# A change to a kernel

A Trainium2 kernel in raw Bass. Each change is traced through the code before it is run; then its result is given, and at the end why.

## The inputs

From the reference program:

~~~python
kernel_name = 'mk_cond_seq_d4_seqx_r4_861f84'
~~~

The reference program's inputs, by name, type and shape:

~~~text
x: float32 [2, 1024, 256]
cond_256: float32 [2, 64]
L0_cond_norm_w: float32 [256, 64]
L0_cond_up_w: float32 [2048, 256]
L0_cond_down_w: float32 [256, 1024]
L1_cond_Wd: float32 [128, 256]
L1_cond_bd: float32 [128]
L1_cond_Wu: float32 [256, 128]
L1_cond_bu: float32 [256]
L1_cond_Wdd: float32 [32768, 64]
L1_cond_bdd: float32 [32768]
L1_cond_Wdu: float32 [32768, 64]
L1_cond_bdu: float32 [32768]
L2_cond_attn_gamma_w: float32 [256, 64]
L2_cond_attn_beta_w: float32 [256, 64]
L2_cond_W_q: float32 [256, 256]
L2_cond_W_k: float32 [256, 256]
L2_cond_W_v: float32 [256, 256]
L2_cond_W_o: float32 [256, 256]
L2_cond_attn_alpha_w: float32 [256, 64]
L2_cond_ffn_gamma_w: float32 [256, 64]
L2_cond_ffn_beta_w: float32 [256, 64]
L2_cond_gate_w: float32 [1024, 256]
L2_cond_hidden_w: float32 [1024, 256]
L2_cond_out_w: float32 [256, 1024]
L2_cond_out_b: float32 [256]
L2_cond_ffn_alpha_w: float32 [256, 64]
L3_cond_weight: float32 [256]
L3_cond_bias: float32 [256]
L3_cond_lin_w: float32 [256, 64]
L3_cond_lin_b: float32 [256]
~~~

## The kernel

This version passes the check below. Parts that the changes do not touch are left out, as marked.

~~~python
import numpy as np
import concourse.bass as bass
from concourse import mybir
from contextlib import ExitStack
F32 = mybir.dt.float32
F32R = mybir.dt.float32r
BF16 = mybir.dt.bfloat16
ALU = mybir.AluOpType
ACT = mybir.ActivationFunctionType
AX = mybir.AxisListType
B, S, D, FF, C = 2, 1024, 256, 1024, 64
P = 128
KD = D // P
NT = B * S // P
TB = S // P
NG = NT // 4
W = 4 * P
NB = 128
FT = FF // P
HEADS, DH = 16, 16
HG = HEADS // 4
GRP = B * HG
HIDE = 12
# ... lines 24 to 27 left out
KB = 1024
TRIO = ((0, 0), (0, 1), (1, 0))
def build(nc, xT, x, condT, smallW, upT, downT, wddT, bddT, wdT, wuT, bduT, bd, bu,
          qkvT, woT, ghT, outT, outb, rows3, out):
    ctx = ExitStack()
    with ctx:
        def sem(name):
            return ctx.enter_context(nc.semaphore(name))
        base = 16 * KB + 128
        arena = ctx.enter_context(nc.sbuf_tensor("arena", [P, 207 * KB // 4 - 32], F32))
        def at(name, shape, dt, off):
            return nc.alloc_sbuf_tensor_at(name, shape, dt, offset=base + off)
        X = at("X", [P, NT, D], F32, 0)
        c0 = 16 * KB
# ... lines 42 to 44 left out
        identF = at("identF", [P, P], F32, c0 + 1280)
        identB = at("identB", [P, P], BF16, c0 + 1792)
        ones = at("ones", [P, P], F32, c0 + 2048)
        VEC = at("VEC", [P, 10, B], F32, c0 + 2560)
        alphaA = at("alphaA", [P, B, D], F32, c0 + 2688)
# ... lines 50 to 56 stand in the diff
        persist = c0 + 13312
# ... lines 58 to 63 stand in the diff
        wuH = at("wuH", [NB, B, D], F32R, l1off + 4 * KB)
        wuL = at("wuL", [NB, B, D], F32R, l1off + 6 * KB)
        QTS = at("QTS", [P, 2, FT, P], BF16, l1off)
        VS = at("VS", [P, 2, TB, P], F32, l1off)
        qkvoff = l1off + 8 * KB
        qkvH = at("qkvH", [P, KD, 3 * D], F32R, qkvoff)
        qkvL = at("qkvL", [P, KD, 3 * D], F32R, qkvoff + 6 * KB)
        dwn = at("dwn", [P, FT, D], BF16, qkvoff + 12 * KB)
        OA = at("OA", [P, NT, D], F32, qkvoff)
        Boff = qkvoff + 16 * KB
        upH = at("upH", [P, KD, 2 * FF], F32R, Boff)
# ... lines 75 to 80 stand in the diff
        XN = at("XN", [P, 4, D], F32, Boff + 14 * KB)
        A32 = at("A32", [P, KD, W], F32, Boff + 18 * KB)
        AH = at("AH", [P, KD, W], F32R, Boff + 22 * KB)
        AL = at("AL", [P, KD, W], F32R, Boff + 26 * KB)
        junk2 = at("junk2", [P, 2, D], F32, Boff + 30 * KB)
# ... lines 86 to 90 left out
        ooH = at("ooH", [P, FT, D], F32R, Coff)
        ooL = at("ooL", [P, FT, D], F32R, Coff + 8 * KB)
        Doff = Coff + 32 * KB
        ring = at("ring", [P, 3, 4 * W], F32, Doff)
        downRaw = at("downRaw", [P, FT, D], F32, Doff + 24 * KB)
# ... lines 96 to 104 stand in the diff
        Foff = Doff + 32 * KB
        XTR = at("XTR", [P, 2, KD, W], F32, Foff)
        HH = at("HH", [P, 2, KD, W], F32R, Foff + 8 * KB)
        HL = at("HL", [P, 2, KD, W], F32R, Foff + 16 * KB)
# ... lines 109 to 120 left out
        QS = [[at(f"QS{s}{p}", [P, S], F32R, stackoff[s] + 4 * KB * p) for p in range(2)] for s in range(3)]
        KS = [[at(f"KS{s}{p}", [P, S], F32R, stackoff[s] + 8 * KB + 4 * KB * p) for p in range(2)] for s in range(3)]
        SH = at("SH", [P, FT, W], F32R, Foff)
        SL = at("SL", [P, FT, W], F32R, Foff + 16 * KB)
# ... lines 125 to 131 left out
        OH = at("OH", [P, KD, W], F32R, Coff + 16 * KB)
        OL = at("OL", [P, KD, W], F32R, Coff + 20 * KB)
# ... lines 134 to 136 left out
        w3 = at("w3", [P, 3, D], F32, Goff)
        PS = ctx.enter_context(nc.psum_tensor("PS", [P, 8, W], F32))
        PSB = PS[:, 6, :].bitcast(BF16)
# ... lines 140 to 151 left out
        ld_cond, ld_small, ld_rows = sem("ld_cond"), sem("ld_small"), sem("ld_rows")
# ... lines 153 to 159 left out
        ld_w3 = sem("ld_w3")
# ... lines 161 to 163 left out
        vec_mm, vec_ready, condB_made, bc_mm, bc_read = (sem(n) for n in (
            "vec_mm", "vec_ready", "condB_made", "bc_mm", "bc_read"))
        tar_made, l3_made = sem("tar_made"), sem("l3_made")
# ... lines 167 to 169 left out
        u_mm, gelu_made, hid_made, qb_made, qt_mm, qt_read, y_mm, x1_made = (sem(n) for n in (
            "u_mm", "gelu_made", "hid_made", "qb_made", "qt_mm", "qt_read", "y_mm", "x1_made"))
        delta_mm, delta_read, l1w_ready, qkvw_ready, wo_ready = (sem(n) for n in (
            "delta_mm", "delta_read", "l1w_ready", "qkvw_ready", "wo_ready"))
        tx_mm, t1h_made, t1l_made, dn_mm, r32_made, rl_made, up1_mm, x2_made = (sem(n) for n in (
            "tx_mm", "t1h_made", "t1l_made", "dn_mm", "r32_made", "rl_made", "up1_mm", "x2_made"))
        ms2_made, rs2_made, xn_made, txn_mm, a_made, ah_made, al_made = (sem(n) for n in (
            "ms2_made", "rs2_made", "xn_made", "txn_mm", "a_made", "ah_made", "al_made"))
        qkv_mm, qh_made, qkv_read = sem("qkv_mm"), sem("qh_made"), sem("qkv_read")
        q_out = [sem(f"q_out{i}") for i in range(2)]
        v_out = [sem(f"v_out{i}") for i in range(2)]
# ... lines 181 to 184 left out
        s1_mm, s1_read, mx_made, mr_made = sem("s1_mm"), sem("s1_read"), sem("mx_made"), sem("mr_made")
        s2_mm, exp_made, pv_mm, o_read = (sem(n) for n in ("s2_mm", "exp_made", "pv_mm", "o_read"))
        gh_split, oo_split = sem("gh_split"), sem("oo_split")
        to_mm, oh_made, ol_made, acc_mm, acc_read = (sem(n) for n in (
            "to_mm", "oh_made", "ol_made", "acc_mm", "acc_read"))
        x3_made, ms3_made, rs3_made, xn5_made, txn5_mm, a5_made, a5h_made, a5l_made = (sem(n) for n in (
# ... lines 191 to 196 stand in the diff
        block = ctx.enter_context(nc.Block())
        def gblock(g):
            return g // HG, g % HG
        @block.sync
        def _(sp):
# ... lines 202 to 208 left out
            for s in range(4):
                sp.dma_start(RAW[:, s, :, :], upT[:, :, UPCOL[s]:UPCOL[s] + W]).then_inc(ld_up[s], 16)
# ... lines 211 to 218 stand in the diff
            sp.wait_ge(up_split, 4)
            sp.dma_start(qkvRaw[:, :, :], qkvT).then_inc(ld_qkv, 16)
            sp.dma_start(woRaw[:, :, :], woT).then_inc(ld_wo, 16)
            for t_, s_ in ((baseD, wdT), (biasD, bddT)):
                sp.dma_start(t_[:, :, :], s_).then_inc(ld_base, 16)
            for t_, s_ in ((baseU, wuT), (biasU, bduT)):
                sp.dma_start(t_[:, :], s_).then_inc(ld_base, 16)
            for t in range(3, 16):
                sp.wait_ge(delta_mm, t - 2)
                sp.dma_start(ring[:, t % 3, :], wddT[t, :, :]).then_inc(ld_ring[t % 3], 16)
                if t % 4 == 3 and 2 + t // 4 - 1 < NG + 1 and t // 4 >= 0:
                    c = 2 + t // 4
# ... lines 231 to 236 stand in the diff
                    sp.dma_start(deltas[m, :, j:32:4, :], E[32 * j:32 * j + 4, 8 * m:8 * m + 8, :]).then_inc(deltas_out, 16)
            sp.wait_ge(deltas_out, 8 * 16)
            sp.dma_start(dltD[:, :, :, :], deltas[0].rearrange("(h b) c w -> h b (c w)", h=2)
                         .rearrange("h b (p n) -> p h b n", p=P)).then_inc(deltas_in, 16)
# ... lines 241 to 254 stand in the diff
                for i in range(4):
                    a = 4 * g + i
# ... lines 257 to 265 stand in the diff
                    r = (4 * hg + h) * DH
                    for n, (qh, kh) in enumerate(((0, 0), (0, 1), (1, 0))):
                        o = 64 * (h % 2) + DH * n
                        for which, half, tiles in ((0, qh, QS), (1, kh, KS)):
                            sp.dma_start(tiles[g % 3][h // 2][o:o + DH, :].bitcast(F32),
                                         qkd[which, half, r:r + DH, b * S:(b + 1) * S]).then_inc(stack_in[g % 3], 16)
            def values(g):
                b, hg = gblock(g)
                sp.dma_start(VS[:, g % 2, :, :],
                             vd[hg, b * S:(b + 1) * S, :].rearrange("(t p) c -> p t c", p=P)).then_inc(v_in[g % 2], 16)
            def maxima(g):
                sp.dma_start(md[g], MR[:, g % 2, :, :].bitcast(F32)).then_inc(m_out[g % 2], 16)
                sp.wait_ge(m_out[g % 2], 16 * (g // 2 + 1))
                for h in range(4):
                    o = 64 * (h % 2) + 48
# ... lines 281 to 291 stand in the diff
            maxima(0)
            for g in range(GRP):
                if g + 1 < GRP:
                    sp.wait_ge(mr_made, g + 2)
                    maxima(g + 1)
                if g < 2:
# ... lines 298 to 303 stand in the diff
                if g + 2 < GRP:
                    sp.wait_ge(pv_mm, 16 * (g + 1))
                    values(g + 2)
            for a in range(NT):
# ... lines 308 to 312 left out
        def _(gp):
            count = [0]
            def link(ins):
                count[0] += 1
                ins.then_inc(gp_step, 1)
                gp.wait_ge(gp_step, count[0])
# ... lines 319 to 331 left out
            gp.wait_ge(x1_made, NT)
            gp.wait_ge(deltas_out, 8 * 16)
            for s in range(3):
                for p in range(2):
# ... lines 336 to 351 stand in the diff
                    gp.wait_ge(qkv_mm, 8 * NG)
                c = UPCOL[s]
                link(nc.gpsimd.tensor_copy(ghH[:, :, c:c + W], RAW[:, s, :, :]))
                nc.gpsimd.tensor_tensor(ghL[:, :, c:c + W], RAW[:, s, :, :], ghH[:, :, c:c + W],
                                        ALU.subtract).then_inc(gh_split, 1)
# ... lines 357 to 363 left out
            for s in range(NG + 2):
                if s >= 2:
# ... lines 366 to 369 left out
                    for i in range(4):
                        a = 4 * c + i
                        gp.wait_ge(ymul_made, a + 1)
                        nc.gpsimd.tensor_tensor(Y[:, a % 8, :], Y[:, a % 8, :], l3add[:, a // TB, :],
                                                ALU.add).then_inc(y_made, 1)
# ... lines 375 to 380 stand in the diff
                        n = FT * c + f
                        gp.wait_ge(sh_made, n + 1)
                        if c >= 1 and f == 0:
                            gp.wait_ge(acc_mm, ACC_FO(c - 1))
                        nc.gpsimd.tensor_tensor(SL[:, f, :], S32[:, n % 2, :], SH[:, f, :],
# ... lines 386 to 392 left out
        def _(act):
# ... lines 394 to 399 left out
            for t in range(NT + 1):
# ... lines 401 to 409 left out
                if t >= 1:
# ... lines 411 to 414 left out
                    nc.scalar.activation(QTS[:, v % 2, :, :].rearrange("p f n -> p (f n)"), PSB[:, 0:FF],
                                         ACT.Copy).then_inc(qt_read, 1)
# ... lines 417 to 423 stand in the diff
                        act.wait_ge(dn_mm, s)
                    nc.scalar.activation(T1H[:, :, :], PS[:, 0:2, :], ACT.Copy).then_inc(t1h_made, 1)
                if s >= 3:
                    for j in range(4):
                        m = 4 * (s - 3) + j
                        n = 8 * (s - 3) + j
                        act.wait_ge(qkv_mm, n + 1)
# ... lines 431 to 437 stand in the diff
                        act.wait_ge(x2_made, a // 2 + 1)
                        if a >= 2:
                            act.wait_ge(ms2_made, a - 1)
                        nc.scalar.activation(junk2[:, a % 2, :], X[:, a, :], ACT.Square,
                                             accum_out=ms2[:, a:a + 1]).then_inc(ms2_made, 1)
                    act.wait_ge(rs2_made, c + 1)
                    if c >= 1:
                        act.wait_ge(txn_mm, c)
# ... lines 446 to 464 stand in the diff
                    if I >= 3:
                        act.wait_ge(pv_mm, I - 2)
# ... lines 467 to 473 stand in the diff
            out_copy(2 * GRP - 1)
# ... lines 475 to 509 left out
        def _(dve):
            count = [0]
            def link(ins):
                count[0] += 1
                ins.then_inc(dve_step, 1)
                dve.wait_ge(dve_step, count[0])
# ... lines 516 to 560 left out
            for t in range(NT):
# ... lines 562 to 586 left out
                if t == 5:
                    dve.wait_ge(ld_base, 64)
                    nc.vector.scalar_tensor_tensor(baseD[:, :, :], biasD[:, :, :], 0.1, baseD[:, :, :], ALU.mult, ALU.add)
                    link(nc.vector.scalar_tensor_tensor(baseU[:, :], biasU[:, :], 0.1, baseU[:, :], ALU.mult, ALU.add))
# ... lines 591 to 596 stand in the diff
                link(nc.vector.scalar_tensor_tensor(dltU[:, b, :], dltU[:, b, :], 0.1, baseU[:, :], ALU.mult, ALU.add))
            split(wdH[:, :, :, :], wdL[:, :, :, :], dltD[:, :, :, :])
# ... lines 599 to 605 stand in the diff
                        dve.wait_ge(dn_mm, s)
                    nc.vector.tensor_tensor(T1L[:, :, :], PS[:, 0:2, :], T1H[:, :, :], ALU.subtract).then_inc(t1l_made, 1)
                if s >= 3:
# ... lines 609 to 614 left out
                    for i in range(4):
                        a, n = 4 * c + i, 8 * c + 4 + i
                        dve.wait_ge(qkv_mm, n + 1)
                        if a >= 2:
                            dve.wait_ge(v_out[a % 2], 16 * (a // 2))
                        nc.vector.tensor_copy(VP[:, a % 2, :, 0:DH], PS[:, 6 + n % 2, 0:D]
                                              .rearrange("p (h d) -> p h d", d=DH)).then_inc(qkv_read, 1)
# ... lines 622 to 627 stand in the diff
                if s < NG:
                    dve.wait_ge(dn_mm, s + 1)
                    link(nc.vector.tensor_scalar(R32[:, :], PS[:, 2, :], bdv[:, 0:1], 0.0, ALU.add, ALU.max))
                    if s >= 1:
# ... lines 632 to 676 stand in the diff
                unit[0] += 1
            def normalise(hf):
# ... lines 679 to 685 stand in the diff
                nc.vector.tensor_tensor(OA[:, t0:t0 + 4, 64 * hg:64 * hg + 64].rearrange("p c (h e) -> p c h e", h=4),
                                        o[:, :, :, 0:DH], RC[:, :, :].unsqueeze(3).broadcast_to([P, 4, 4, DH]),
# ... lines 688 to 706 stand in the diff
                        normalise((16 * g + i) // 8 - 1)
            normalise(2 * GRP - 1)
            s1_units = unit[0]
# ... lines 710 to 719 left out
            for s in range(NG + 2):
                if s < NG:
# ... lines 722 to 724 left out
                    nc.vector.tensor_tensor(OL[:, :, :], PS[:, 0:2, :], OH[:, :, :], ALU.subtract).then_inc(ol_made, 1)
                if s >= 2:
# ... lines 727 to 732 stand in the diff
                        nc.vector.bn_aggr(mv4[:, 2 * a:2 * a + 2], bn6[:, 6 * a:6 * a + 6]).then_inc(mv_made, 1)
# ... lines 734 to 763 left out
        def _(pe):
            def passes(dst, stationary, moving, first=True, last=True):
                for n, (a, b_) in enumerate(TRIO):
                    mm = nc.tensor.matmul(dst, stationary[a], moving[b_], start=(first and n == 0),
                                          stop=(last and n == 2))
                return mm
# ... lines 770 to 786 left out
            for t in range(NT + 1):
# ... lines 788 to 819 left out
                if t >= 1:
# ... lines 821 to 824 left out
                    if v >= 1:
                        pe.wait_ge(x1_made, v)
                    for f in range(FT):
# ... lines 828 to 835 stand in the diff
                        pe.wait_ge(hid_made, 2 * NT)
                    else:
                        pe.wait_ge(t1l_made, s)
                    for i in range(4):
                        for k in range(KD):
# ... lines 841 to 865 stand in the diff
                    for j in range(2):
                        if j == 0 and c >= 1:
                            pe.wait_ge(x2_made, 2 * c - 1)
# ... lines 869 to 888 stand in the diff
                    if s == 0:
                        pe.wait_ge(l1w_ready, 1)
                    else:
                        pe.wait_ge(x2_made, 2 * s)
                    for k in range(KD):
# ... lines 894 to 943 stand in the diff
                    I = 16 * g + i
                    qh, kt = i // 8, i % 8
# ... lines 946 to 958 stand in the diff
                    if i == 12 and g + 1 < GRP:
# ... lines 960 to 974 left out
            for s in range(NG + 2):
                if s < NG:
                    if s >= 1:
                        pe.wait_ge(a5_made, 2 * s)
                    for i in range(4):
                        for k in range(KD):
                            mm = nc.tensor.transpose(PS[:, k, P * i:P * i + P], OA[:, 4 * s + i, P * k:P * k + P], identF[:, :])
                    mm.then_inc(to_mm, 1)
                if s >= 2:
                    c = s - 2
                    pe.wait_ge(sl_made, FT * c + FT)
                    if c == 0:
                        pe.wait_ge(oo_split, 2)
                    for j in range(2):
                        bank = acc_bank()
# ... lines 990 to 998 stand in the diff
                    for j in range(2):
                        bank = acc_bank()
                        for i in (2 * j, 2 * j + 1):
                            dst = PS[:, bank, D * (i % 2):D * (i % 2) + D]
                            ts = slice(P * i, P * i + P)
                            for k in range(KD):
                                mm = passes(dst, (OH[:, k, ts], OL[:, k, ts]), (woH[:, k, :], woL[:, k, :]), k == 0, k == KD - 1)
                        mm.then_inc(acc_mm, 1)
                if 1 <= s <= NG:
# ... lines 1008 to 1011 left out
                    for f in range(FT):
# ... lines 1013 to 1015 left out
                        for vg in range(2):
                            ws = slice(FF * vg + P * f, FF * vg + P * f + P)
                            for k in range(KD):
                                mm = passes(PS[:, 3 + 2 * vg + n % 2, :], (ghH[:, k, ws], ghL[:, k, ws]),
                                            (A5H[:, k, :], A5L[:, k, :]), k == 0, k == KD - 1)
                        mm.then_inc(gh_mm, 1)
                if s < NG:
                    pe.wait_ge(xn5_made, 4 * s + 4)
                    pe.wait_ge(ol_made, s + 1)
                    for i in range(4):
# ... lines 1026 to 1031 stand in the diff
def ACC_FO(c):
    return 2 * min(c + 2, NG) + 2 * (c + 1)
def kernel(**inputs):
# ... lines 1035 to 1038 left out
    def rows(w, k):
# ... lines 1040 to 1077 left out
~~~

## The check

Each version is built for the chip and then run in the instruction-level simulator with its race detector on. The run must end, and the outputs must be finite and agree with the reference within bounds. A version can fail by a data race, a semaphore race, a deadlock, NaN or inf, wrong values, a read of memory that it has not written, or a refusal by the build. The simulator fills memory that was never written with NaN and refuses most reads of bytes that still belong to an earlier tile. The race detector takes semaphore waits and drains, with what follows from them, as order. Queue order serves between TensorE's matmuls and transposes, except in the row-tile case below; on another engine it does not order a compute instruction's write after an earlier compute instruction's read, whatever the distance. It also counts as data races, when nothing orders them, two engines on one PSUM bank and 32-partition quadrant, reads included; two matmuls from different row tiles of one tiling mode into one bank and quadrant; and two Pool instructions in which different Q7 cores both read or both write the same 16 partitions, the cores being counted from each operand's start partition. A wait on an engine's compute instruction covers its earlier compute instructions. Most reads of SBUF or PSUM bytes last written under another tensor's name are refused, padding included.

## Change 1, to the kernel above

~~~diff
--- before.py
+++ after.py
@@ -50,7 +50,8 @@
         alphaF = at("alphaF", [P, B, D], F32, c0 + 4736)
         l3mul = at("l3mul", [P, D], F32, c0 + 6784)
         l3add = at("l3add", [P, B, D], F32, c0 + 7808)
-        rowsB = at("rowsB", [1, 2, D], F32, c0 + 9856)
+        buB = at("buB", [P, D], F32, c0 + 9856)
+        outbB = at("outbB", [P, D], F32, c0 + 10880)
         bdv = at("bdv", [NB, 1], F32, c0 + 11904)
         st = at("st", [P, 160], F32, c0 + 11936)
         st2 = at("st2", [P, 160], F32, c0 + 12576)
@@ -58,6 +59,7 @@
         woH = at("woH", [P, KD, D], F32R, persist)
         woL = at("woL", [P, KD, D], F32R, persist + 2 * KB)
         QB = at("QB", [P, 2, FF], BF16, persist + 4 * KB)
+        abF = at("abF", [P, B, D], F32, persist + 4 * KB)
         l1off = persist + 8 * KB
         wdH = at("wdH", [P, KD, B, NB], F32R, l1off)
         wdL = at("wdL", [P, KD, B, NB], F32R, l1off + 2 * KB)
@@ -75,6 +77,7 @@
         upL = at("upL", [P, KD, 2 * FF], F32R, Boff + 16 * KB)
         T1H = at("T1H", [P, KD, W], F32R, Boff)
         T1L = at("T1L", [P, KD, W], F32R, Boff + 4 * KB)
+        QF = at("QF", [P, 2, W], F32, Boff)
         R32 = at("R32", [NB, W], F32, Boff + 8 * KB)
         RH = at("RH", [NB, W], F32R, Boff + 10 * KB)
         RL = at("RL", [NB, W], F32R, Boff + 12 * KB)
@@ -96,9 +99,8 @@
         PT = at("PT", [P, HIDE, W], F32, Doff)
         OTS = at("OTS", [P, 2, W], F32, Doff + 24 * KB)
         MR = at("MR", [32, 2, 2, P], F32R, Doff + 28 * KB)
-        MP = at("MP", [P, 2, 64], F32, Doff + 30 * KB)
         NM = at("NM", [32, P], F32, Doff + 31 * KB)
-        MX = at("MX", [P, 2, 32], F32, Doff + 30 * KB + 512)
+        MX = at("MX", [P, 2, 32], F32, Doff + 30 * KB)
         RC = at("RC", [P, 4, 4], F32, Doff + 30 * KB + 768)
         QE = at("QE", [P, 2, 2, W], F32R, Doff)
         VP = at("VP", [P, 2, HEADS, 32], F32, Doff + 8 * KB)
@@ -191,6 +193,7 @@
             "x3_made", "ms3_made", "rs3_made", "xn5_made", "txn5_mm", "a5_made", "a5h_made", "a5l_made"))
         gh_mm, silu_made, s32_made, sh_made, sl_made = (sem(n) for n in (
             "gh_mm", "silu_made", "s32_made", "sh_made", "sl_made"))
+        xb_made, xb5_made, ab_made, ql_made = (sem(n) for n in ("xb_made", "xb5_made", "ab_made", "ql_made"))
         mv_made, rs4_made, ymul_made, y_made = sem("mv_made"), sem("rs4_made"), sem("ymul_made"), sem("y_made")
         y_out = [sem(f"y_out{i}") for i in range(8)]
         up_w = (upH, upL)
@@ -211,8 +214,8 @@
             for c in range(NG):
                 sp.dma_start(X[:, 4 * c:4 * c + 4, :], x[:, 4 * c:4 * c + 4, :]).then_inc(ld_x[c], 16)
             sp.dma_start(downRaw[:, :, :], downT).then_inc(ld_down, 16)
-            sp.dma_start(rowsB[:, 0, :], bu).then_inc(ld_rows, 16)
-            sp.dma_start(rowsB[:, 1, :], outb).then_inc(ld_rows, 16)
+            for t_, s_ in ((buB, bu), (outbB, outb)):
+                sp.dma_start(t_[:, :], s_.partition_broadcast(P).rearrange("p a n -> p (a n)")).then_inc(ld_rows, 16)
             sp.dma_start(bdv[:, :], bd).then_inc(ld_rows, 16)
             for t in range(3):
                 sp.dma_start(ring[:, t, :], wddT[t, :, :]).then_inc(ld_ring[t], 16)
@@ -231,6 +234,10 @@
                     if c < NG:
                         sp.wait_ge(xt_split, c - 1)
                         sp.dma_start(XTR[:, c % 2, :, :], xT[:, :, c * W:(c + 1) * W]).then_inc(ld_xt[c % 2], 16)
+            sp.wait_ge(qkvw_ready, 1)
+            for i in range(3):
+                sp.dma_start(w3[:, i, :], rows3[i:i + 1, :].partition_broadcast(P)
+                             .rearrange("p a n -> p (a n)")).then_inc(ld_w3, 16)
             for m in range(2):
                 sp.wait_ge(delta_read, 8 * m + 8)
                 for j in range(4):
@@ -241,14 +248,12 @@
             for h in range(2):
                 sp.dma_start(dltU[64 * h:64 * h + 64, :, :], deltas[1, 2 * h:2 * h + 2, :, :]
                              .rearrange("b c w -> b (c w)").rearrange("b (p n) -> p b n", p=64)).then_inc(deltas_in, 16)
-            sp.wait_ge(qkvw_ready, 1)
-            for i in range(3):
-                sp.dma_start(w3[:, i, :], rows3[i:i + 1, :].partition_broadcast(P)
-                             .rearrange("p a n -> p (a n)")).then_inc(ld_w3, 16)
-            for g in range(NG):
+            def store(g):
                 for j in range(4):
                     m = 4 * g + j
                     sp.wait_ge(qkv_read, 8 * g + j + 1)
+                    if g >= NG // 2:
+                        sp.wait_ge(ql_made, m - 2 * NG + 1)
                     for hl in range(2):
                         sp.dma_start(qkd[j // 2, hl, P * (j % 2):P * (j % 2) + P, g * W:(g + 1) * W],
                                      QE[:, m % 2, hl, :].bitcast(F32)).then_inc(q_out[m % 2], 16)
@@ -257,9 +262,10 @@
                     sp.wait_ge(qkv_read, 8 * g + 4 + i + 1)
                     sp.dma_start(vd[:, P * a:P * a + P, :].rearrange("g p c -> p g c"),
                                  VP[:, a % 2, :, :].rearrange("p (g h) c -> p g (h c)", g=HG)).then_inc(v_out[a % 2], 16)
-            for s in range(2):
-                sp.wait_ge(q_out[s], 32 * 2 * NG)
-                sp.wait_ge(v_out[s], 16 * NT // 2)
+            def stored(g):
+                for s in range(2):
+                    sp.wait_ge(q_out[s], 32 * 2 * (g + 1))
+                    sp.wait_ge(v_out[s], 32 * (g + 1))
             def stacks(g):
                 b, hg = gblock(g)
                 for h in range(4):
@@ -281,11 +287,19 @@
                     sp.dma_start(QS[g % 3][h // 2][o:o + 2, :].rearrange("p (t n) -> p t n", n=P).bitcast(F32),
                                  md[g, 8 * h:8 * h + 8].rearrange("t l n -> l t n")).then_inc(m_in[g % 2], 16)
             sp.wait_ge(consts_made, 3)
-            for g in range(3):
+            for g in range(NG // 2):
+                store(g)
+            stored(NG // 2 - 1)
+            stacks(0)
+            sp.wait_ge(up1_mm, 2 * NG)
+            values(0)
+            for g in (1, 2):
                 stacks(g)
-                if g < 2:
-                    values(g)
+            values(1)
+            for g in range(NG // 2, NG):
+                store(g)
             sp.wait_ge(l3_made, 1)
+            sp.wait_ge(l1w_ready, 1)
             for s in range(4):
                 sp.dma_start(RAW[:, s, :, :], ghT[:, :, UPCOL[s]:UPCOL[s] + W]).then_inc(ld_gh[s], 16)
             sp.wait_ge(mr_made, 1)
@@ -298,6 +312,8 @@
                     sp.wait_ge(gh_split, 2 * g + 2)
                     sp.dma_start(RAW[:, g, :, :].rearrange("p k n -> p (k n)"),
                                  outT[:, 4 * g:4 * g + 4, :].rearrange("p k n -> p (k n)")).then_inc(ld_oo[g], 16)
+                if g == 0:
+                    stored(NG - 1)
                 if g + 3 < GRP:
                     sp.wait_ge(s2_mm, 64 * (g + 1))
                     stacks(g + 3)
@@ -336,16 +352,32 @@
                     for h in range(2):
                         link(nc.gpsimd.memset(KS[s][p][64 * h + 32:64 * h + 64, :].bitcast(F32), 1.0))
             gp.nop().then_inc(consts_made, 1)
-            for s in range(NG + 2):
-                if s >= 1 and s - 1 < NG:
+            gp.wait_ge(ld_rows, 48)
+            gp.wait_ge(bc_read, 3)
+            for b in range(B):
+                nc.gpsimd.tensor_tensor(abF[:, b, :], alphaF[:, b, :], outbB[:, :], ALU.mult).then_inc(ab_made, 1)
+            def a_low(c):
+                gp.wait_ge(ah_made, c + 1)
+                if c >= 1:
+                    gp.wait_ge(qkv_mm, 8 * c)
+                nc.gpsimd.tensor_tensor(AL[:, :, :], A32[:, :, :], AH[:, :, :], ALU.subtract).then_inc(al_made, 1)
+            for s in range(NG + 1):
+                if s >= 1:
                     c = s - 1
                     gp.wait_ge(ms2_made, 4 * c + 4)
                     rstd(rs2[:, 4 * c:4 * c + 4], ms2[:, 4 * c:4 * c + 4], 1.0 / D, EPS).then_inc(rs2_made, 1)
-                if s >= 2 and s - 2 < NG:
-                    gp.wait_ge(ah_made, s - 1)
-                    if s >= 3:
-                        gp.wait_ge(qkv_mm, 8 * (s - 2))
-                    nc.gpsimd.tensor_tensor(AL[:, :, :], A32[:, :, :], AH[:, :, :], ALU.subtract).then_inc(al_made, 1)
+                if s < NG:
+                    gp.wait_ge(tx_mm, s + 1)
+                    nc.gpsimd.tensor_tensor(X[:, 4 * s:4 * s + 4, :], X[:, 4 * s:4 * s + 4, :],
+                                            buB[:, :].unsqueeze(1).broadcast_to([P, 4, D]), ALU.add).then_inc(xb_made, 1)
+                if s >= 2:
+                    a_low(s - 2)
+            for m in range(2 * NG, 4 * NG):
+                if m == 3 * NG:
+                    a_low(NG - 1)
+                gp.wait_ge(qkv_read, 8 * (m // 4) + m % 4 + 1)
+                nc.gpsimd.tensor_tensor(QE[:, m % 2, 1, :], QF[:, m % 2, :], QE[:, m % 2, 0, :],
+                                        ALU.subtract).then_inc(ql_made, 1)
             for s in range(4):
                 gp.wait_ge(ld_gh[s], 16)
                 if s == 0:
@@ -375,6 +407,10 @@
                 if s < NG:
                     gp.wait_ge(ms3_made, 4 * s + 4)
                     rstd(rs3[:, 4 * s:4 * s + 4], ms3[:, 4 * s:4 * s + 4], 1.0 / D, EPS).then_inc(rs3_made, 1)
+                    gp.wait_ge(xn5_made, 4 * s + 4)
+                    gp.wait_ge(ab_made, 2)
+                    nc.gpsimd.tensor_tensor(X[:, 4 * s:4 * s + 4, :], X[:, 4 * s:4 * s + 4, :],
+                                            abF[:, s // 2:s // 2 + 1, :].broadcast_to([P, 4, D]), ALU.add).then_inc(xb5_made, 1)
                 if 1 <= s <= NG:
                     c = s - 1
                     for f in range(FT):
@@ -417,7 +453,17 @@
                 if t < NT:
                     act.wait_ge(delta_mm, t + 1)
                     nc.scalar.activation(E[:, t, :], PS[:, 4 + t % 2, :], ACT.Copy).then_inc(delta_read, 1)
-            for s in range(NG + 3):
+            act.wait_ge(tar_made, 1)
+            nc.scalar.activation(l3add[:, :, :], l3add[:, :, :], ACT.Tanh).then_inc(tar_made, 1)
+            def affine(c):
+                b = c // 2
+                act.wait_ge(txn_mm, c + 1)
+                if c >= 1:
+                    act.wait_ge(al_made, c)
+                for k in range(KD):
+                    nc.scalar.activation(A32[:, k, :], PS[:, 4 + k, :], ACT.Identity,
+                                         scale=VEC[:, 2 + k, b:b + 1], bias=VEC[:, 4 + k, b:b + 1]).then_inc(a_made, 1)
+            for s in range(NG + 1):
                 if s < NG:
                     act.wait_ge(tx_mm, s + 1)
                     if s >= 1:
@@ -431,7 +477,7 @@
                         if m >= 2:
                             act.wait_ge(q_out[m % 2], 32 * (m // 2))
                         nc.scalar.activation(QE[:, m % 2, 0, :], PS[:, 6 + n % 2, :], ACT.Copy).then_inc(qh_made, 1)
-                if s >= 1 and s - 1 < NG:
+                if s >= 1:
                     c = s - 1
                     for i in range(4):
                         a = 4 * c + i
@@ -446,19 +492,27 @@
                     for i in range(4):
                         a = 4 * c + i
                         nc.scalar.activation(XN[:, i, :], X[:, a, :], ACT.Copy, scale=rs2[:, a:a + 1]).then_inc(xn_made, 1)
-                if s >= 2 and s - 2 < NG:
-                    c, b = s - 2, (s - 2) // 2
-                    act.wait_ge(txn_mm, c + 1)
-                    if c >= 1:
-                        act.wait_ge(al_made, c)
-                    for k in range(KD):
-                        nc.scalar.activation(A32[:, k, :], PS[:, 4 + k, :], ACT.Identity,
-                                             scale=VEC[:, 2 + k, b:b + 1], bias=VEC[:, 4 + k, b:b + 1]).then_inc(a_made, 1)
-            act.wait_ge(tar_made, 1)
-            nc.scalar.activation(l3add[:, :, :], l3add[:, :, :], ACT.Tanh).then_inc(tar_made, 1)
+                if s >= 2:
+                    affine(s - 2)
+            affine(NG - 1)
+            act.wait_ge(dn_mm, NG)
+            for c in range(NG // 2, NG):
+                for j in range(8):
+                    n = 8 * c + j
+                    act.wait_ge(qkv_mm, n + 1)
+                    if j < 4:
+                        m = 4 * c + j
+                        act.wait_ge(q_out[m % 2], 32 * (m // 2))
+                        nc.scalar.activation(QE[:, m % 2, 0, :], PS[:, 6 + n % 2, :], ACT.Copy).then_inc(qh_made, 1)
+                        nc.scalar.activation(QF[:, m % 2, :], PS[:, 6 + n % 2, :], ACT.Copy).then_inc(qkv_read, 1)
+                    else:
+                        a = 4 * c + j - 4
+                        act.wait_ge(v_out[a % 2], 16 * (a // 2))
+                        nc.scalar.activation(VP[:, a % 2, :, 0:DH], PS[:, 6 + n % 2, 0:D]
+                                             .rearrange("p (h d) -> p h d", d=DH), ACT.Copy).then_inc(qkv_read, 1)
             def out_copy(hf):
                 act.wait_ge(pv_mm, 8 * (hf + 1))
-                nc.scalar.activation(OTS[:, hf % 2, :], PS[:, 6 + hf % 2, :], ACT.Copy).then_inc(o_read, 1)
+                nc.scalar.activation(OTS[:, hf % 2, :], PS[:, 7, :], ACT.Copy).then_inc(o_read, 1)
             for g in range(GRP):
                 for i in range(16):
                     I = 16 * g + i
@@ -467,7 +521,7 @@
                     for h in range(4):
                         e = 4 * I + h
                         act.wait_ge(s2_mm, e + 1)
-                        nc.scalar.activation(PT[:, e % HIDE, :], PS[:, 3 + e % 3, :], ACT.Exp,
+                        nc.scalar.activation(PT[:, e % HIDE, :], PS[:, 4 + e % 3, :], ACT.Exp,
                                              scale=0.25).then_inc(exp_made, 1)
                     if i % 8 == 0 and I >= 8:
                         out_copy(I // 8 - 1)
@@ -591,6 +645,17 @@
                 if t >= 1:
                     x1(t - 1)
             x1(NT - 1)
+            dve.wait_ge(ld_w3, 48)
+            nc.vector.tensor_tensor(l3mul[:, :], w3[:, 0, :], w3[:, 0, :], ALU.mult)
+            for b in range(B):
+                last = nc.vector.tensor_tensor(l3add[:, b, :], l3add[:, b, :], w3[:, 2, :], ALU.add)
+            last.then_inc(tar_made, 1)
+            dve.wait_ge(tar_made, 2)
+            for b in range(B):
+                link(nc.vector.tensor_tensor(l3add[:, b, :], l3add[:, b, :], w3[:, 1, :], ALU.add))
+                link(nc.vector.tensor_tensor(l3add[:, b, :], l3add[:, b, :], w3[:, 0, :], ALU.mult))
+                last = nc.vector.tensor_tensor(l3add[:, b, :], l3add[:, b, :], w3[:, 1, :], ALU.add)
+            last.then_inc(l3_made, 1)
             dve.wait_ge(deltas_in, 48)
             for b in range(B):
                 nc.vector.scalar_tensor_tensor(dltD[:, :, b, :], dltD[:, :, b, :], 0.1, baseD[:, :, :], ALU.mult, ALU.add)
@@ -599,7 +664,12 @@
             split(wuH[:, :, :], wuL[:, :, :], dltU[:, :, :]).then_inc(l1w_ready, 1)
             for s in range(2):
                 link(nc.vector.memset(VP[:, s, :, :], 1.0))
-            for s in range(NG + 3):
+            def a_high(c):
+                dve.wait_ge(a_made, 2 * c + 2)
+                if c >= 1:
+                    dve.wait_ge(qkv_mm, 8 * c)
+                nc.vector.tensor_copy(AH[:, :, :], A32[:, :, :]).then_inc(ah_made, 1)
+            for s in range(NG + 1):
                 if s < NG:
                     dve.wait_ge(t1h_made, s + 1)
                     if s >= 1:
@@ -622,6 +692,8 @@
                 if s >= 1 and s - 1 < NG:
                     for j in range(2):
                         a = 4 * (s - 1) + 2 * j
+                        if j == 0:
+                            dve.wait_ge(xb_made, s)
                         dve.wait_ge(up1_mm, a // 2 + 1)
                         nc.vector.tensor_tensor(X[:, a:a + 2, :], PS[:, 3 - j, :].rearrange("p (a d) -> p a d", a=2),
                                                 X[:, a:a + 2, :], ALU.add).then_inc(x2_made, 1)
@@ -632,45 +704,23 @@
                         dve.wait_ge(up1_mm, 2 * s)
                     split(RH[:, :], RL[:, :], R32[:, :]).then_inc(rl_made, 1)
                     dve.wait_ge(rl_made, s + 1)
-                if s >= 2 and s - 2 < NG:
-                    c = s - 2
-                    dve.wait_ge(a_made, 2 * c + 2)
-                    if c >= 1:
-                        dve.wait_ge(qkv_mm, 8 * c)
-                    nc.vector.tensor_copy(AH[:, :, :], A32[:, :, :]).then_inc(ah_made, 1)
-            dve.wait_ge(ld_w3, 48)
-            nc.vector.tensor_tensor(l3mul[:, :], w3[:, 0, :], w3[:, 0, :], ALU.mult)
-            for b in range(B):
-                last = nc.vector.tensor_tensor(l3add[:, b, :], l3add[:, b, :], w3[:, 2, :], ALU.add)
-            last.then_inc(tar_made, 1)
-            dve.wait_ge(tar_made, 2)
-            for b in range(B):
-                link(nc.vector.tensor_tensor(l3add[:, b, :], l3add[:, b, :], w3[:, 1, :], ALU.add))
-                link(nc.vector.tensor_tensor(l3add[:, b, :], l3add[:, b, :], w3[:, 0, :], ALU.mult))
-                last = nc.vector.tensor_tensor(l3add[:, b, :], l3add[:, b, :], w3[:, 1, :], ALU.add)
-            last.then_inc(l3_made, 1)
+                if s >= 2:
+                    a_high(s - 2)
             unit = [0]
-            def max_pair(R):
+            def max_unit(R):
                 g, r = R // 32, R % 32
-                p, qt, kh = r // 16, (r // 2) % 8, r % 2
+                c = 8 * (2 * (r // 16) + r % 2) + (r // 2) % 8
                 if r == 0 and g >= 2:
-                    dve.wait_ge(mx_made, g - 1)
-                for j in range(2):
-                    c = 32 * kh + 8 * (2 * p + j) + qt
-                    dve.wait_ge(s1_mm, unit[0] + 1)
-                    nc.vector.tensor_reduce(MP[:, g % 2, c:c + 1], PS[:, unit[0] % 3, :], AX.X,
-                                            ALU.max).then_inc(s1_read, 1)
-                    unit[0] += 1
-            def combine(g, units_done):
-                dve.wait_ge(s1_read, units_done)
-                if g >= 2:
                     dve.wait_ge(mr_made, g - 1)
-                nc.vector.tensor_tensor(MX[:, g % 2, :], MP[:, g % 2, 0:32], MP[:, g % 2, 32:64], ALU.max).then_inc(mx_made, 1)
+                k = 2 * (unit[0] % 2)
+                dve.wait_ge(s1_mm, unit[0] + 1)
+                nc.vector.tensor_reduce(MX[:, g % 2, c:c + 1], PS[:, k:k + 2, :], AX.XY, ALU.max).then_inc(s1_read, 1)
+                unit[0] += 1
             def neg_max(g):
                 dve.wait_ge(s1_mm, unit[0] + 1)
                 if g >= 2:
                     dve.wait_ge(m_out[g % 2], 16 * (g // 2))
-                link(nc.vector.tensor_scalar(NM[:, :], PS[0:32, unit[0] % 3, 0:P], -1.0, None, ALU.mult))
+                link(nc.vector.tensor_scalar(NM[:, :], PS[0:32, 2 * (unit[0] % 2), 0:P], -1.0, None, ALU.mult))
                 nc.vector.tensor_copy(MR[:, g % 2, 0, :], NM[:, :]).then_inc(s1_read, 1)
                 dve.wait_ge(s1_read, unit[0] + 1)
                 nc.vector.tensor_tensor(MR[:, g % 2, 1, :], NM[:, :], MR[:, g % 2, 0, :], ALU.subtract).then_inc(mr_made, 1)
@@ -679,7 +729,7 @@
                 g, qh = hf // 2, hf % 2
                 b, hg = gblock(g)
                 dve.wait_ge(s1_mm, unit[0] + 1)
-                o = PS[:, unit[0] % 3, :].rearrange("p (c h e) -> p c h e", c=4, h=4)
+                o = PS[:, 2 * (unit[0] % 2), :].rearrange("p (c h e) -> p c h e", c=4, h=4)
                 dve.wait_ge(s1_read, unit[0])
                 link(nc.vector.reciprocal(RC[:, :, :], o[:, :, :, DH]))
                 t0 = TB * b + 4 * qh
@@ -688,19 +738,17 @@
                                         ALU.mult).then_inc(s1_read, 1)
                 unit[0] += 1
             for R in range(32 + LEAD):
-                if R == 32:
-                    combine(0, unit[0])
-                max_pair(R)
+                max_unit(R)
+                if R == 8:
+                    a_high(NG - 1)
                 if R == 33:
                     neg_max(0)
             for g in range(GRP):
                 for i in range(16):
                     for p in range(2):
                         R = 32 * (g + 1) + LEAD + 2 * i + p
-                        if i == 12 and p == 0 and g + 1 < GRP:
-                            combine(g + 1, unit[0])
                         if R < 32 * GRP:
-                            max_pair(R)
+                            max_unit(R)
                     if i == 12 and g + 1 < GRP:
                         neg_max(g + 1)
                     if i % 8 == 2 and 16 * g + i >= 8:
@@ -727,6 +775,8 @@
                     c = s - 2
                     for i in range(4):
                         a = 4 * c + i
+                        if i == 0:
+                            dve.wait_ge(xb5_made, c + 1)
                         if i % 2 == 0:
                             link(residual(a, alphaF))
                         link(nc.vector.bn_stats(bn6[:, 6 * a:6 * a + 6], X[:, a, :]))
@@ -828,8 +878,36 @@
                         mm = nc.tensor.matmul(PS[:, 7, D * (v % 2):D * (v % 2) + D], QTS[:, v % 2, f, :], dwn[:, f, :],
                                               start=(f == 0), stop=(f == FT - 1))
                     mm.then_inc(y_mm, 1)
-            pe.wait_ge(ld_rows, 48)
-            for s in range(NG + 3):
+            def project(c, j):
+                n = 8 * c + j
+                if j == 0:
+                    pe.wait_ge(al_made, c + 1)
+                if n == 0:
+                    pe.wait_ge(qkvw_ready, 1)
+                    pe.wait_ge(x1_made, NT)
+                if n >= 2:
+                    pe.wait_ge(qkv_read, n - 1)
+                for k in range(KD):
+                    if j < 4:
+                        ws = slice(P * j, P * j + P)
+                        mm = passes(PS[:, 6 + n % 2, :], (qkvH[:, k, ws], qkvL[:, k, ws]),
+                                    (AH[:, k, :], AL[:, k, :]), k == 0, k == KD - 1)
+                    else:
+                        ts = slice(P * (j - 4), P * (j - 4) + P)
+                        mm = passes(PS[:, 6 + n % 2, 0:D], (AH[:, k, ts], AL[:, k, ts]),
+                                    (qkvH[:, k, 2 * D:3 * D], qkvL[:, k, 2 * D:3 * D]), k == 0, k == KD - 1)
+                mm.then_inc(qkv_mm, 1)
+            def turn_normed(c):
+                pe.wait_ge(xn_made, 4 * c + 4)
+                if c == 0:
+                    pe.wait_ge(delta_read, 16)
+                else:
+                    pe.wait_ge(a_made, 2 * c)
+                for i in range(4):
+                    for k in range(KD):
+                        mm = nc.tensor.transpose(PS[:, 4 + k, P * i:P * i + P], XN[:, i, P * k:P * k + P], identF[:, :])
+                mm.then_inc(txn_mm, 1)
+            for s in range(NG + 1):
                 if s < NG:
                     pe.wait_ge(x1_made, 4 * s + 4)
                     if s == 0:
@@ -841,25 +919,8 @@
                             mm = nc.tensor.transpose(PS[:, k, P * i:P * i + P], X[:, 4 * s + i, P * k:P * k + P], identF[:, :])
                     mm.then_inc(tx_mm, 1)
                 if s >= 3:
-                    c = s - 3
-                    pe.wait_ge(al_made, c + 1)
-                    if c == 0:
-                        pe.wait_ge(qkvw_ready, 1)
-                        pe.wait_ge(x1_made, NT)
                     for j in range(8):
-                        n = 8 * c + j
-                        if n >= 2:
-                            pe.wait_ge(qkv_read, n - 1)
-                        for k in range(KD):
-                            if j < 4:
-                                ws = slice(P * j, P * j + P)
-                                mm = passes(PS[:, 6 + n % 2, :], (qkvH[:, k, ws], qkvL[:, k, ws]),
-                                            (AH[:, k, :], AL[:, k, :]), k == 0, k == KD - 1)
-                            else:
-                                ts = slice(P * (j - 4), P * (j - 4) + P)
-                                mm = passes(PS[:, 6 + n % 2, 0:D], (AH[:, k, ts], AL[:, k, ts]),
-                                            (qkvH[:, k, 2 * D:3 * D], qkvL[:, k, 2 * D:3 * D]), k == 0, k == KD - 1)
-                        mm.then_inc(qkv_mm, 1)
+                        project(s - 3, j)
                 if s >= 1 and s - 1 < NG:
                     c, b = s - 1, (s - 1) // 2
                     pe.wait_ge(rl_made, c + 1)
@@ -869,20 +930,10 @@
                         for i in (2 * j, 2 * j + 1):
                             ts = slice(P * i, P * i + P)
                             dst = PS[:, 3 - j, D * (i % 2):D * (i % 2) + D]
-                            nc.tensor.matmul(dst, ones[0:1, :], rowsB[:, 0, :], start=True, stop=False)
-                            mm = passes(dst, (RH[:, ts], RL[:, ts]), (wuH[:, b, :], wuL[:, b, :]), False, True)
+                            mm = passes(dst, (RH[:, ts], RL[:, ts]), (wuH[:, b, :], wuL[:, b, :]))
                         mm.then_inc(up1_mm, 1)
-                if s >= 2 and s - 2 < NG:
-                    c = s - 2
-                    pe.wait_ge(xn_made, 4 * c + 4)
-                    if c == 0:
-                        pe.wait_ge(delta_read, 16)
-                    else:
-                        pe.wait_ge(a_made, 2 * c)
-                    for i in range(4):
-                        for k in range(KD):
-                            mm = nc.tensor.transpose(PS[:, 4 + k, P * i:P * i + P], XN[:, i, P * k:P * k + P], identF[:, :])
-                    mm.then_inc(txn_mm, 1)
+                if s >= 2:
+                    turn_normed(s - 2)
                 if s < NG:
                     b = s // 2
                     pe.wait_ge(t1l_made, s + 1)
@@ -894,50 +945,60 @@
                         mm = passes(PS[:, 2, :], (wdH[:, k, b, :], wdL[:, k, b, :]), (T1H[:, k, :], T1L[:, k, :]),
                                     k == 0, k == KD - 1)
                     mm.then_inc(dn_mm, 1)
-            unit = [0]
-            def ring_free():
-                if unit[0] >= 3:
-                    pe.wait_ge(s1_read, unit[0] - 2)
-            def max_pair(R):
+            unit, group_end = [0], []
+            def slot_free():
+                if unit[0] >= 2:
+                    pe.wait_ge(s1_read, unit[0] - 1)
+                unit[0] += 1
+                return 2 * ((unit[0] - 1) % 2)
+            def max_unit(R):
                 g, r = R // 32, R % 32
-                p, qt, kh = r // 16, (r // 2) % 8, r % 2
+                p, qt, j = r // 16, (r // 2) % 8, r % 2
                 if r == 0:
                     pe.wait_ge(stack_in[g % 3], 384 * (g // 3 + 1))
-                for j in range(2):
-                    ring_free()
-                    rows = slice(64 * j, 64 * j + 48)
-                    nc.tensor.matmul(PS[:, unit[0] % 3, :], QS[g % 3][p][rows, P * qt:P * qt + P],
-                                     KS[g % 3][p][rows, W * kh:W * kh + W], start=True, stop=True).then_inc(s1_mm, 1)
-                    unit[0] += 1
+                bank = slot_free()
+                rows = slice(64 * j, 64 * j + 48)
+                for kh in range(2):
+                    mm = nc.tensor.matmul(PS[:, bank + kh, :], QS[g % 3][p][rows, P * qt:P * qt + P],
+                                          KS[g % 3][p][rows, W * kh:W * kh + W], start=True, stop=True)
+                mm.then_inc(s1_mm, 1)
+                if r == 31:
+                    group_end.append(unit[0])
             def max_turn(g):
-                pe.wait_ge(mx_made, g + 1)
-                ring_free()
-                nc.tensor.transpose(PS[0:32, unit[0] % 3, 0:P], MX[:, g % 2, :], identF[:, :]).then_inc(s1_mm, 1)
-                unit[0] += 1
+                bank = slot_free()
+                pe.wait_ge(s1_read, group_end[g])
+                nc.tensor.transpose(PS[0:32, bank, 0:P], MX[:, g % 2, :], identF[:, :]).then_inc(s1_mm, 1)
             def out_turn(hf):
                 pe.wait_ge(o_read, hf + 1)
-                ring_free()
+                bank = slot_free()
                 for c in range(4):
-                    mm = nc.tensor.transpose(PS[:, unit[0] % 3, P * c:P * c + P], OTS[:, hf % 2, P * c:P * c + P], identF[:, :])
+                    mm = nc.tensor.transpose(PS[:, bank, P * c:P * c + P], OTS[:, hf % 2, P * c:P * c + P], identF[:, :])
                 mm.then_inc(s1_mm, 1)
-                unit[0] += 1
             def weigh(I):
                 g, qh, kt = I // 16, (I // 8) % 2, I % 8
                 hf = I // 8
                 pe.wait_ge(exp_made, 4 * I + 4)
-                if kt == 0 and hf >= 2:
-                    pe.wait_ge(o_read, hf - 1)
+                if kt == 0 and hf >= 1:
+                    pe.wait_ge(o_read, hf)
                 if I % 16 == 0:
                     pe.wait_ge(v_in[g % 2], 16 * (g // 2 + 1))
                 for h in range(4):
-                    mm = nc.tensor.matmul(PS[32 * h:32 * h + 32, 6 + hf % 2, :], VS[:, g % 2, kt, 32 * h:32 * h + 32],
+                    mm = nc.tensor.matmul(PS[32 * h:32 * h + 32, 7, :], VS[:, g % 2, kt, 32 * h:32 * h + 32],
                                           PT[:, (4 * I + h) % HIDE, :], start=(kt == 0), stop=(kt == 7))
                 mm.then_inc(pv_mm, 1)
-            pe.wait_ge(qkv_read, 8 * NG)
+            turn_normed(NG - 1)
+            for j in range(4):
+                project(NG // 2, j)
+            pe.wait_ge(x2_made, 2 * NG)
             for R in range(32 + LEAD):
-                max_pair(R)
+                max_unit(R)
                 if R == 33:
                     max_turn(0)
+                if R < 4:
+                    project(NG // 2, 4 + R)
+                elif R in PROJ_AT:
+                    project(NG - 1, PROJ_AT.index(R))
+            pe.wait_ge(qkv_read, 8 * NG)
             for g in range(GRP):
                 pe.wait_ge(m_in[g % 2], 64 * (g // 2 + 1))
                 for i in range(16):
@@ -946,13 +1007,13 @@
                     for p in range(2):
                         R = 32 * (g + 1) + LEAD + 2 * i + p
                         if R < 32 * GRP:
-                            max_pair(R)
+                            max_unit(R)
                         for j in range(2):
                             e = 4 * I + 2 * p + j
                             if e >= 3:
                                 pe.wait_ge(exp_made, e - 2)
                             rows = slice(64 * j, 64 * j + 50)
-                            nc.tensor.matmul(PS[:, 3 + e % 3, :], KS[g % 3][p][rows, P * kt:P * kt + P],
+                            nc.tensor.matmul(PS[:, 4 + e % 3, :], KS[g % 3][p][rows, P * kt:P * kt + P],
                                              QS[g % 3][p][rows, W * qh:W * qh + W], start=True, stop=True).then_inc(s2_mm, 1)
                     if I >= 1:
                         weigh(I - 1)
@@ -990,9 +1051,8 @@
                         for i in (2 * j, 2 * j + 1):
                             dst = PS[:, bank, D * (i % 2):D * (i % 2) + D]
                             ts = slice(P * i, P * i + P)
-                            nc.tensor.matmul(dst, ones[0:1, :], rowsB[:, 1, :], start=True, stop=False)
                             for f in range(FT):
-                                mm = passes(dst, (SH[:, f, ts], SL[:, f, ts]), (ooH[:, f, :], ooL[:, f, :]), False, f == FT - 1)
+                                mm = passes(dst, (SH[:, f, ts], SL[:, f, ts]), (ooH[:, f, :], ooL[:, f, :]), f == 0, f == FT - 1)
                         mm.then_inc(acc_mm, 1)
                 if s < NG:
                     pe.wait_ge(ol_made, s + 1)
@@ -1026,6 +1086,7 @@
                         for k in range(KD):
                             mm = nc.tensor.transpose(PS[:, k, P * i:P * i + P], XN5[:, i, P * k:P * k + P], identF[:, :])
                     mm.then_inc(txn5_mm, 1)
+PROJ_AT = (20, 22, 24, 26, 28, 30, 32, 34)
 UPCOL = (0, FF, W, FF + W)
 def ACC_WO(s):
     return 2 * (s + 1) + 2 * max(0, s - 1)
~~~

### Trace

1. Hunks in order.
- Memory: `rowsB` becomes `buB` and `outbB` (1 KiB each, c0+9856 and c0+10880). `abF` is laid over `QB` and `QF` over `T1H`. `MP` goes and `MX` moves to Doff+30 KiB.
- Semaphores: `xb_made`, `xb5_made`, `ab_made`, `ql_made`.
- sync: broadcast loads, earlier `w3` loads, `store(g)` and `stored(g)`, `stacks(0..2)` and `values(0..1)` between the two halves of the stores, `stored(NG - 1)` inside the g loop.
- Pool: `abF`, the `bu` add into X, `a_low`, low halves of q for m=8..15, the `abF` add into X.
- ScalarE: tanh earlier, `affine`, second-half evacuation of q and v, `out_copy` on bank 7, exp from banks 4 to 6.
- VectorE: l3 work earlier, `a_high`, `max_unit` over two banks, slots 0 and 2, no `combine`.
- TensorE: `project`, `turn_normed`, two-bank slots, projection mixed with the max units, no bias matmuls. `PROJ_AT` is new.

2. Layout. `buB` ends at c0+10880 and `outbB` at c0+11904, exactly where `bdv` starts. `MX` takes 256 bytes, Doff+30720 to 30976, below `RC` at +31488. `QF` is 2×512×4 = 4 KiB, the extent of `T1H`. All fit.

3. Does `abF` overwrite live `QB`? Pool has passed `gp.wait_ge(x1_made, NT)`, which follows the last `y_mm`, and the `QB` transposes precede it. It also waits `ld_rows` 48 and `bc_read` 3; the writer of `alphaF` is left out. `QF` is first written after `act.wait_ge(dn_mm, NG)`, and dn reads of `T1H` follow `t1l_made`, so `T1H` is dead. Closed by those waits.

4. Can `qkv_read` be met by the wrong engine's increment? VectorE gives 1 to 16 (c=0,1), ScalarE 17 to 32. `project(2,0)` has n=16 and waits only `qkv_read` 15, so n=15's increment looks loose. But it first waits `al_made` 3. That is `a_low(2)`, after `ah_made` 3, which is `a_high(2)` at s=4, behind VectorE's eight reads of c=1 in its stream; a wait on an instruction covers its earlier ones. Increment 16 precedes n=16.

5. q low halves, second half. At m=8 ScalarE waits `q_out[0]` ≥ 128, so m=6 is stored. It writes `QE[0,0]`, then `QF[0]` with `qkv_read` 17; Pool waits 8·2+0+1 = 17 and writes `QE[0,1]`. The store of m=8 waits `ql_made` 1. At m=10 ScalarE waits `q_out[0]` ≥ 160, which needs that store, so `QF[0]` has been read. The last, m=15, waits 224, the store of m=13. The ring is ordered internally.

6. Deadlock around the second half. TensorE issues `project(2,0..3)`; n=20 needs `qkv_read` 19, so m=10, so sync must reach `store(2)`. Before that sync needs `stored(1)`, `up1_mm` 8 and the stacks, none of which needs the second half. `a_high(3)` after R=8 waits `qkv_mm` 24, issued by TensorE at R=3, while VectorE has freed the slots through R=8. Pool runs `a_low(3)` at m=12, after m=11. `project(3,0)` comes at R=20. No cycle appears.

7. Loop bounds: s=0..4 gives `project(0)`, `project(1)`, `affine`, `a_high`, `turn_normed` and `a_low` for c=0..2, and the separate c=3 calls follow. `values(0)` and `values(1)` overwrite `wdH`, `wdL`, `wuH`, `wuL` after `up1_mm` 8, whose matmuls end their use. Groups 0 to 3 have b=0, columns 0 to 1023, and `stored(1)` waits `q_out` 128 and `v_out` 64: exactly stores 0 and 1.

8. PSUM: slots 0 and 2 cover banks 0 to 3; `pe.wait_ge(x2_made, 2 * NG)` precedes unit 0. Banks 4 and 5 leave `turn_normed(3)` through `a_made`, which `al_made` 4 follows. Bank 6 is freed by `qkv_read` 32, bank 7 by the same. `weigh` waits `o_read` hf for the single bank 7. `max_turn` waits `group_end[g]` reads. Closed.

9. What did the removed wait also protect? The old code waited all of `q_out` and `v_out` before any stack. `PT` is at Doff with 12 slots of 2 KiB, Doff to +24 KiB. `QE` is Doff to +8 KiB, `VP` is +8 to +12 KiB. So PT slots 0 and 1 are `QE[0]`, slots 2 and 3 `QE[1]`, slots 4 and 5 `VP[0]` and `VP[1]`. The question is what orders the last stores' reads of `QE` and `VP` before the first exps.

10. Follow it. `store(3)` issues m=14, reading `QE[0]`, and m=15, reading `QE[1]`, then a=14 and a=15 reading `VP`. Their completion is `q_out[0]` = 256, `q_out[1]` = 256, `v_out` = 128. ScalarE's largest waits are 224 (m=14, 15) and 112 (a=14, 15). Sync next waits `l3_made`, `l1w_ready` and `mr_made` 1, and runs `maxima(0)`, whose only DMA wait is `m_out`. `m_in[0]` 64 then releases TensorE at g=0; the s2 matmul gives `s2_mm` 1 and ScalarE writes `PT[:, 0, :]`. TensorE's other gate, `qkv_read` 32, says only that ScalarE wrote `VP`.

11. `stored(NG - 1)` runs at g == 0, but after `sp.wait_ge(mr_made, 2)` and `maxima(1)`. `mr_made` 2 comes from `neg_max(1)` at i == 12 of g=0, when many exps have been written. So that wait is too late for PT slots 0 to 5.

12. Could issue order save it? The md and QS transfers of `maxima(0)` are issued on the same queue after the stores. The Trainium skill's DMA page says completion is not FIFO per issuing engine and that the completion semaphore is the ordering to rely on. Nothing waited on implies `q_out` 256 or `v_out` 128. The store's read of `QE[0]` and the exp's write to `PT[:, 0, :]` are unordered, as for `VP` and slots 4 and 5.

13. Remaining places. Pool's add of `buB` into X waits `tx_mm` s+1, and VectorE's x2 waits `xb_made` s before the same tiles. The later `abF` add waits `xn5_made`, and the residual waits `xb5_made`. Bias matmuls removed, `passes` now starts with `first` true. Operands are SBUF for Pool. No further fault seen.

14. Weighing: the write of `PT` over `QE` and `VP` with store DMAs still unwaited holds on every schedule as a missing order, whatever the timing. The new waits elsewhere close. The forecast is a data race between the last q and v stores and the first exp writes.

Verdict before the run: it fails with a data race (chance of passing: 8 in 100).

### Result

The version passed the check.

## Why change 1 passed

A near version failed with a data race:

~~~text
RaceCondition: Single-core race (core 0)
WRITE(VS_75) without proper synchronization with prior op READ(wuH_72) which is PE instruction #937, but this WRITE is only synchronized with PE instructions through #925. The current op is SDMA packets on HWDGE queue of SP (qSPDynamicHW) engines 0,1,2,3,4,5,6,7,8,9,10,11,12,13,14,15 (#129 on engine 0).
Prior Instruction I-5369 :  PE Matmult out=[dt.float32@PS_set+1280:[[4096, 128], [1, 256]]] in=[dt.float32r@wuH_72_set+256:[[512, 128], [1, 256]], dt.float32r@RL_87_set+384:[[512, 128], [1, 128]]] start_tensor_calc=False stop_tensor_calc=True tile_size=(128, 128) tile_position=(0, 0)  update:S[up1_mm]++1
[cut]
~~~

From that version to this one:

~~~diff
--- before.py
+++ after.py
@@ -291,8 +291,10 @@
                 store(g)
             stored(NG // 2 - 1)
-            for g in range(2):
+            stacks(0)
+            sp.wait_ge(up1_mm, 2 * NG)
+            values(0)
+            for g in (1, 2):
                 stacks(g)
-                values(g)
-            stacks(2)
+            values(1)
             for g in range(NG // 2, NG):
                 store(g)
~~~

The race detector came closest to firing where `VS` lies over the four `wdH`, `wdL`, `wuH` and `wuL` buffers. `VS` slot 0 covers the first two, slot 1 covers `wuH` and `wuL`. The line `sp.wait_ge(up1_mm, 2 * NG)` keeps them apart: each of the four chunks gives two increments, so 8 is the last up matmul, and earlier TensorE instructions, the `wdH` reads among them, are covered.

The near version had no such wait. Its message names a write of `VS_75` against a read of `wuH_72` by a matmul that increments `up1_mm`. By layout that is likely `values(1)`. Offset 256 is b=1; the output is bank 2, columns from 256, so j=1, i=3.

The store reads of `QE` and `VP` under `PT` hold by another route. `maxima(0)` issues the `md[g]` transfer after `store(NG - 1)` on the same queue, sync waits `m_out`, and only then come the loads behind `m_in` and the first exp. `MR` has 32 partitions, so that DMA likely uses all 16 engines. The Trainium skill's DMA page says a later descriptor's completion on an engine's queue means the earlier ones have finished reading. The pass agrees with this.

On a chip. No chip run of this version is shown, and a pass in the simulator leaves that open.

The trace in hindsight. Step 12 went wrong, and step 14 and the verdict rest on it: "Nothing waited on implies `q_out` 256 or `v_out` 128." It took the rule that completion is not FIFO per issuing engine as final and did not count the engines of the later DMA. The page's counterexample is a k = 1 DMA after a k = 16 one. Here the later DMA reads `MR[:, g % 2, :, :]`, 32 partitions, and `md[g]` is indexed `8 * h:8 * h + 8` for four heads, 32 rows, so k = 16. Its increments come from every engine the stores could use. The hazard was also only a read finishing before a write, which same-queue order on one engine does give. Step 10 printed the wait on `m_out` and then dropped it. Step 11 is right that `stored(NG - 1)` comes late, but that wait serves the later stacks of the second batch, not `PT`. Step 7 did close the near version's fault with `up1_mm` 8.

To carry over. When a completion wait is moved past a reuse of the source buffer, check whether a later DMA on the same queue is waited on and spans all the engines of the earlier one: that orders the earlier reads, while on a sync or scalar queue a later DMA on fewer engines does not order all of them. When loads are moved earlier, match each aliased buffer's last reader to a wait, as `up1_mm` does here.
